# Re-timing the interleaved projection fillers across a row: rope, output-projection and input-transpose slots, an early first half of q 1, and the mask and rotation order

A Trainium2 kernel in raw Bass, reviewed for correctness before it was run.

## The reference

~~~python
import numpy as np
import jax
import jax.numpy as jnp
def _softmax(x, axis=-1):
    return jax.nn.softmax(x, axis=axis)
def _gelu(x):
    return jax.nn.gelu(x, approximate=True)
def _silu(x):
    return jax.nn.silu(x)
def _sigmoid(x):
    return jax.nn.sigmoid(x)
def _layernorm(x, axis=-1, eps=1e-05):
    m = jnp.mean(x, axis=axis, keepdims=True)
    v = jnp.var(x, axis=axis, keepdims=True)
    return (x - m) / jnp.sqrt(v + eps)
def _scatter_add(tgt, idx, src, axis=0):
    return tgt.at[idx].add(src)
def _segment_sum(src, seg, n):
    return jax.ops.segment_sum(src, seg, n)
kernel_name = 'mk_prb_d1_jaxref_r8_7d2ec1'
def setup_inputs(seed: int=0):
    np.random.seed(seed)
    _w = jnp.asarray
    def _L0_attn_setup():
        import jax, jax.numpy as jnp
        import numpy as np
        B, T, C = (2, 256, 256)
        N_HEAD, N_KV, HEAD_DIM = (32, 8, 64)
        REPEATS = N_HEAD // N_KV
        WINDOW = 128
        ROPE_BASE = 10000.0
        def _rope(q, k):
            D = q.shape[-1]
            inv_freq = 1.0 / ROPE_BASE ** (jnp.arange(0, D, 2, dtype=jnp.float32) / D)
            ang = jnp.arange(q.shape[2], dtype=jnp.float32)[:, None] * inv_freq[None, :]
            cos = jnp.concatenate([jnp.cos(ang), jnp.cos(ang)], axis=-1)
            sin = jnp.concatenate([jnp.sin(ang), jnp.sin(ang)], axis=-1)
            def rot_half(x):
                x1, x2 = jnp.split(x, 2, axis=-1)
                return jnp.concatenate([-x2, x1], axis=-1)
            def apply(x):
                return x * cos + rot_half(x) * sin
            return (apply(q), apply(k))
        key = jax.random.key(seed)
        ks = jax.random.split(key, 5)
        s = 0.02
        return {'x': jax.random.normal(ks[0], (B, T, C), jnp.float32), 'Wq': jax.random.normal(ks[1], (C, N_HEAD * HEAD_DIM), jnp.float32) * s, 'Wk': jax.random.normal(ks[2], (C, N_KV * HEAD_DIM), jnp.float32) * s, 'Wv': jax.random.normal(ks[3], (C, N_KV * HEAD_DIM), jnp.float32) * s, 'Wo': jax.random.normal(ks[4], (N_HEAD * HEAD_DIM, C), jnp.float32) * s}
    _L0_attn_in = _L0_attn_setup()
    def _L0_ffn_setup():
        import jax, jax.numpy as jnp
        import numpy as np
        HIDDEN = 256
        INTER = 1024
        SCALE = 64.0
        def fwht(x):
            orig_shape = x.shape
            n = orig_shape[-1]
            x = x.reshape(-1, n)
            h = 1
            while h < n:
                x = x.reshape(-1, n // (2 * h), 2, h)
                a, b = (x[:, :, 0, :], x[:, :, 1, :])
                x = jnp.stack([a + b, a - b], axis=2).reshape(-1, n)
                h *= 2
            return (x / jnp.sqrt(jnp.asarray(n, x.dtype))).reshape(orig_shape)
        key = jax.random.key(seed)
        ks = jax.random.split(key, 8)
        inp = jax.random.normal(ks[0], (4, 256, HIDDEN), dtype=jnp.float32)
        SU_ug = jnp.where(jax.random.bernoulli(ks[1], 0.5, (HIDDEN,)), 1.0, -1.0).astype(jnp.float32)
        SU_dp = jnp.where(jax.random.bernoulli(ks[2], 0.5, (INTER,)), 1.0, -1.0).astype(jnp.float32)
        Wscale_ug = jax.random.uniform(ks[3], (2 * INTER,), jnp.float32, 0.5, 1.5)
        Wscale_dp = jax.random.uniform(ks[4], (HIDDEN,), jnp.float32, 0.5, 1.5)
        W_up = jax.random.normal(ks[5], (INTER, HIDDEN), dtype=jnp.float32) * 0.02
        W_gate = jax.random.normal(ks[6], (INTER, HIDDEN), dtype=jnp.float32) * 0.02
        W_down = jax.random.normal(ks[7], (HIDDEN, INTER), dtype=jnp.float32) * 0.02
        return {'input': inp, 'SU_ug': SU_ug, 'SU_dp': SU_dp, 'Wscale_ug': Wscale_ug, 'Wscale_dp': Wscale_dp, 'W_up': W_up, 'W_gate': W_gate, 'W_down': W_down}
    _L0_ffn_in = _L0_ffn_setup()
    _d = {'L0_attn_x': _L0_attn_in['x'], 'L0_attn_Wq': _L0_attn_in['Wq'], 'L0_attn_Wk': _L0_attn_in['Wk'], 'L0_attn_Wv': _L0_attn_in['Wv'], 'L0_attn_Wo': _L0_attn_in['Wo'], 'L0_ffn_SU_ug': _L0_ffn_in['SU_ug'], 'L0_ffn_SU_dp': _L0_ffn_in['SU_dp'], 'L0_ffn_Wscale_ug': _L0_ffn_in['Wscale_ug'], 'L0_ffn_Wscale_dp': _L0_ffn_in['Wscale_dp'], 'L0_ffn_W_up': _L0_ffn_in['W_up'], 'L0_ffn_W_gate': _L0_ffn_in['W_gate'], 'L0_ffn_W_down': _L0_ffn_in['W_down']}
    _x0 = _d['L0_attn_x']
    _d['L0_attn_x'] = jax.random.normal(jax.random.fold_in(jax.random.key(seed), 1), (8, 512, 256), dtype=_x0.dtype)
    del _x0
    return _d
def reference(L0_attn_x, L0_attn_Wq, L0_attn_Wk, L0_attn_Wv, L0_attn_Wo, L0_ffn_SU_ug, L0_ffn_SU_dp, L0_ffn_Wscale_ug, L0_ffn_Wscale_dp, L0_ffn_W_up, L0_ffn_W_gate, L0_ffn_W_down):
    def _L0_attn_ref(x, Wq, Wk, Wv, Wo):
        import jax, jax.numpy as jnp
        import numpy as np
        B, T, C = (2, 256, 256)
        N_HEAD, N_KV, HEAD_DIM = (32, 8, 64)
        REPEATS = N_HEAD // N_KV
        WINDOW = 128
        ROPE_BASE = 10000.0
        def _rope(q, k):
            D = q.shape[-1]
            inv_freq = 1.0 / ROPE_BASE ** (jnp.arange(0, D, 2, dtype=jnp.float32) / D)
            ang = jnp.arange(q.shape[2], dtype=jnp.float32)[:, None] * inv_freq[None, :]
            cos = jnp.concatenate([jnp.cos(ang), jnp.cos(ang)], axis=-1)
            sin = jnp.concatenate([jnp.sin(ang), jnp.sin(ang)], axis=-1)
            def rot_half(x):
                x1, x2 = jnp.split(x, 2, axis=-1)
                return jnp.concatenate([-x2, x1], axis=-1)
            def apply(x):
                return x * cos + rot_half(x) * sin
            return (apply(q), apply(k))
        Bx, Tx, Cx = x.shape
        q = (x @ Wq).reshape(Bx, Tx, N_HEAD, HEAD_DIM).transpose(0, 2, 1, 3)
        k = (x @ Wk).reshape(Bx, Tx, N_KV, HEAD_DIM).transpose(0, 2, 1, 3)
        v = (x @ Wv).reshape(Bx, Tx, N_KV, HEAD_DIM).transpose(0, 2, 1, 3)
        q, k = _rope(q, k)
        qg = q.reshape(Bx, N_KV, REPEATS, Tx, HEAD_DIM)
        scale = 1.0 / jnp.sqrt(jnp.float32(HEAD_DIM))
        scores = jnp.einsum('bgrtd,bgsd->bgrts', qg, k) * scale
        i = jnp.arange(Tx)[:, None]
        j = jnp.arange(Tx)[None, :]
        allowed = (j <= i) & (i - j < WINDOW)
        scores = jnp.where(allowed, scores, -jnp.inf)
        attn = jax.nn.softmax(scores.astype(jnp.float32), axis=-1).astype(q.dtype)
        out = jnp.einsum('bgrts,bgsd->bgrtd', attn, v)
        out = out.reshape(Bx, N_HEAD, Tx, HEAD_DIM).transpose(0, 2, 1, 3).reshape(Bx, Tx, N_HEAD * HEAD_DIM)
        return out @ Wo
    def _L0_ffn_ref(input, SU_ug, SU_dp, Wscale_ug, Wscale_dp, W_up, W_gate, W_down):
        import jax, jax.numpy as jnp
        import numpy as np
        HIDDEN = 256
        INTER = 1024
        SCALE = 64.0
        def fwht(x):
            orig_shape = x.shape
            n = orig_shape[-1]
            x = x.reshape(-1, n)
            h = 1
            while h < n:
                x = x.reshape(-1, n // (2 * h), 2, h)
                a, b = (x[:, :, 0, :], x[:, :, 1, :])
                x = jnp.stack([a + b, a - b], axis=2).reshape(-1, n)
                h *= 2
            return (x / jnp.sqrt(jnp.asarray(n, x.dtype))).reshape(orig_shape)
        n = SU_ug.shape[0]
        x = input.reshape(-1, n)
        x = fwht(x * SU_ug) / SCALE
        x_up = x @ W_up.T * (Wscale_ug[:INTER] * SCALE)
        x_gate = x @ W_gate.T * (Wscale_ug[INTER:] * SCALE)
        x = jax.nn.silu(x_gate) * x_up
        x = fwht(x * SU_dp) / SCALE
        x = x @ W_down.T * (Wscale_dp * SCALE)
        return x.reshape(input.shape)
    x = L0_attn_x
    xn = _layernorm(x, axis=-1)
    x = x + _L0_attn_ref(xn, L0_attn_Wq, L0_attn_Wk, L0_attn_Wv, L0_attn_Wo) + _L0_ffn_ref(xn, L0_ffn_SU_ug, L0_ffn_SU_dp, L0_ffn_Wscale_ug, L0_ffn_Wscale_dp, L0_ffn_W_up, L0_ffn_W_gate, L0_ffn_W_down)
    return x
_drawn_inputs = setup_inputs
def setup_inputs(seed=0):
    import zlib
    import numpy as np
    out = dict(_drawn_inputs(seed))
    spreads = {}
    factors = {'L0_attn_Wq': 8.0, 'L0_attn_Wk': 8.0, 'L0_ffn_Wscale_ug': 3.958, 'L0_ffn_Wscale_dp': 5.499}
    for name, (base, spread) in spreads.items():
        noise = np.random.default_rng([zlib.crc32(name.encode()), seed]).standard_normal(out[name].shape)
        drawn = base * np.exp(spread * noise) if base else spread * noise
        out[name] = jnp.asarray(drawn.astype(out[name].dtype))
    for name, factor in factors.items():
        out[name] = (out[name] * factor).astype(out[name].dtype)
    return out
~~~

## The kernel before

This version passed the check below.

Parts that the change does not touch are left out, as marked.

~~~python
import concourse.bass as bass
from concourse import mybir
from contextlib import ExitStack
import itertools
def attention_and_ffn_block(
    nc: bass.Bass,
    x: bass.AP,
    wq: bass.AP,
    wk: bass.AP,
    wv: bass.AP,
    wo: bass.AP,
    su_in: bass.AP,
    su_mid: bass.AP,
    scale_gate_up: bass.AP,
    scale_down: bass.AP,
    w_gate_up: bass.AP,
    w_down: bass.AP,
    cos: bass.AP,
    sin: bass.AP,
    hadamard: bass.AP,
    identity: bass.AP,
    out: bass.AP,
):
# ... lines 24 to 26 left out
    ALU = mybir.AluOpType
    ACT = mybir.ActivationFunctionType
    AX = mybir.AxisListType
    P = 128
    BATCH, T, C = x.shape
    NH, NKV, D = 32, 8, 64
    HALF = D // 2
    REP = NH // NKV
    CT = C // P
    TT = T // P
    F = w_down.shape[0]
    FT = F // P
    STEPS = NKV * TT
    EPS = 1e-5
    MASKED = -3.0e38
    KV_PER_TILE = P // HALF
    SIDES = NKV // KV_PER_TILE
    ROPE_JOBS = [("k", 0), ("q", 0), ("q", 1), ("q", 2), ("q", 3), ("q", 4), ("k", 1), ("q", 5), ("q", 6), ("q", 7)]
    JOBS = len(ROPE_JOBS)
    K_STACKED = 4 * 16
    Q_STACKED = REP * 2 * 16
    def job(kind, n):
        return ROPE_JOBS.index((kind, n))
    NEXT = 1
    UNITS = STEPS // 2 + 1
    ROPE_SLOTS = {("q", 3, 0): (0, 2, 2), ("q", 4, 0): (4, 5, 6), ("k", 1, 0): (8, 9, 9), ("q", 5, 0): (10, 12, 12),
                  ("q", 6, 0): (14, 16, 16), ("q", 7, 0): (18, 20, 20), ("k", 0, NEXT): (25, 26, 26),
                  ("q", 0, NEXT): (28, 30, 30)}
    X_SLOTS = (23, 24)
    NORMALISED_SLOTS = (10, 12, 14, 16)
    WO_SLOTS = {TT * g + TT + 3 + 2 * part: (g, part) for g in range(1, NKV - 1) for part in range(2)}
    WO_SLOTS[22] = WO_SLOTS.pop(23)
    WO_SLOTS[24] = WO_SLOTS.pop(25)
    WO_SLOTS[32] = WO_SLOTS.pop(33)
    WO_SLOTS |= {6: (0, 0), 7: (0, 1), 33: (NKV - 1, 0)}
    LAST_WO_SLOTS = {n: what for n, what in WO_SLOTS.items() if n < 22}
    LAST_WO_SLOTS |= {23: (4, 0), 25: (4, 1), 27: (5, 0), 29: (5, 1), 31: (6, 0), 32: (6, 1), 33: (NKV - 1, 0)}
    WQ_SPLIT_IN_FFN = {2: 2, 6: 3}
    WQ_SPLIT_SLOT = {2: 4, 8: 5, 12: 6, 16: 7}
    WO_SPLIT_SLOT = {4 * g + 5: g for g in range(2, NKV - 1)} | {31: NKV - 1}
    def rope_jobs(b, n, stage):
        return [(kind, m, b + ahead) for (kind, m, ahead), slots in ROPE_SLOTS.items()
                if slots[stage] == n and b + ahead < BATCH]
    def fillers(b, n):
        found = []
        if n in X_SLOTS and b + 1 < BATCH:
            found.append(("x", b + 1, 0, X_SLOTS.index(n)))
        if n in (1, 3):
            found.append(("v", b, 0, 2 + n // 2))
        for part in range(2):
            found += [(kind, row, m, part) for kind, m, row in rope_jobs(b, n, part)]
        wo_slots = WO_SLOTS if b + 1 < BATCH else LAST_WO_SLOTS
        if n in wo_slots:
            found.append(("wo", b, *wo_slots[n]))
        return found
    HIDDEN_AFTER = {0: [0, 1], 1: [2, 3], 2: [4, 5], 3: [6, 7]}
    USES = [("x", 0, 0, 0), ("x", 0, 0, 1), ("k", 0, 0, 0), ("k", 0, 0, 1), ("q", 0, 0, 0), ("q", 0, 0, 1)]
    for b in range(BATCH):
        for n in range(4):
            for j in HIDDEN_AFTER[n]:
                if n in (1, 2) and j == HIDDEN_AFTER[n][0]:
                    USES += [("q", b, n, 0), ("gate", b, j, 0), ("q", b, n, 1), ("up", b, j, 0)]
                else:
                    USES += [("gate", b, j, 0), ("up", b, j, 0)]
                if b and j == 1:
                    USES.append(("wo", b - 1, NKV - 1, 1))
        USES += [("v", b, 0, 0), ("v", b, 0, 1)]
        for u in range(UNITS):
            if u == UNITS - 1:
                USES += fillers(b, 2 * u)
            if u:
                USES.append(("t", b, 2 * u - 2, 0))
            if u < UNITS - 1:
                USES += fillers(b, 2 * u)
            USES += fillers(b, 2 * u + 1)
    USES.append(("wo", BATCH - 1, NKV - 1, 1))
    TURN = {what: u for u, what in enumerate(USES)}
    assert len(TURN) == len(USES)
    FILLED = list(itertools.accumulate(what[0] != "t" for what in USES))
    def place(*what):
# ... lines 107 to 109 left out
    MASKS = masks_upto(STEPS - 1)
# ... lines 111 to 113 left out
    with ctx:
        def sb(name, shape, dt=fp32):
            return ctx.enter_context(nc.sbuf_tensor(name, shape, dt))
        def sem(name):
            return ctx.enter_context(nc.semaphore(name))
        with ExitStack() as prologue:
            wq_stage = prologue.enter_context(nc.sbuf_tensor("wq_stage", [P, 2, 2, CT, 2 * P], fp32))
            wo_stage = prologue.enter_context(nc.sbuf_tensor("wo_stage", [P, 2, 2, REP // 2, C], fp32))
            kv_stage = prologue.enter_context(nc.sbuf_tensor("kv_stage", [P, 2, CT, NKV * D], fp32))
# ... lines 123 to 130 left out
        wq_split_d = nc.dram_tensor("wq_split_d", [NKV, P, 2, CT, 2 * P], fp32).ap()
        wo_split_d = nc.dram_tensor("wo_split_d", [NKV, P, 2, REP // 2, C], fp32).ap()
# ... lines 133 to 151 left out
        with ExitStack() as prologue:
            gu_stage = prologue.enter_context(nc.sbuf_tensor("gu_stage", [P, CT, 2 * F], fp32))
# ... lines 154 to 175 left out
        S = ctx.enter_context(nc.psum_tensor("S", [P, 2, 2, 2, 2 * P], fp32))
        TR = ctx.enter_context(nc.psum_tensor("TR", [P, REP, P], fp32))
        O = ctx.enter_context(nc.psum_tensor("O", [P, 512], fp32))
        O_half = [O[:, 0:2 * P].rearrange("p (s m q) -> p s m q", s=2, m=2),
                  TR[:, 0:2, :].rearrange("p s (m q) -> p s m q", m=2)]
        PROJ = ctx.enter_context(nc.psum_tensor("PROJ", [P, 2, 512], fp32))
# ... lines 182 to 262 left out
        CONSTS = 3
        @block.sync
        def _(sp):
            tiles = lambda w: w.rearrange("(c p) n -> p c n", p=P)
            def load_wq(b, m):
# ... lines 268 to 273 left out
                if not b:
                    sp.dma_start(wq_stage[:, m % 2, 1, :, :], tiles(wq[:, m * 2 * P:(m + 1) * 2 * P])
                                 ).then_inc(wq_raw[m % 2], 16)
                else:
                    sp.dma_start(wq_ring[:, m % 2, :, :, :].bitcast(fp32), wq_split_d[m, :, :, :, :]).then_inc(wq_loaded[m % 2], 16)
            def save_wq(m):
                wait_apart(sp, "sp", wq_split, m + 1)
                sp.dma_start(wq_split_d[m, :, :, :, :], wq_ring[:, m % 2, :, :, :].bitcast(fp32)).then_inc(wq_saved[m % 2], 16)
            def load_wo(b, g):
# ... lines 283 to 288 left out
                if not b:
                    sp.dma_start(wo_stage[:, g % 2, 1, :, :], wo[g * 2 * P:(g + 1) * 2 * P, :].rearrange("(m p) c -> p m c", p=P)
                                 ).then_inc(wo_raw[g % 2], 16)
                else:
                    sp.dma_start(wo_ring[:, g % 2, :, :, :].bitcast(fp32), wo_split_d[g, :, :, :, :]).then_inc(wo_loaded[g % 2], 16)
            def save_wo(g):
# ... lines 295 to 314 left out
            save_wq(1)
            for b in range(BATCH):
                def stack_k(n):
                    side, j = divmod(n, KV_PER_TILE)
# ... lines 319 to 339 left out
                stack_k(1)
                if b + 1 < BATCH:
                    wait_apart(sp, "sp", acc_init, b + 1)
                    sp.dma_start(x_in[:, :, :], x[b + 1, :, :].rearrange("(t p) c -> p t c", p=P)
# ... lines 344 to 348 left out
                for n in range(2, NKV):
                    order = (stack_q, stack_k) if n == KV_PER_TILE else (stack_k, stack_q)
                    for stack in order:
                        stack(n)
                    if not b and n == 2:
                        save_wo(0)
                        save_wo(1)
                        save_wq(4)
                    if n == (2 if b else 3):
                        load_wq(b, 6)
                    if n >= 3:
# ... lines 360 to 364 left out
                    if n == 4:
                        load_wq(b, 7)
                    if 5 <= n <= 6 and b + 1 < BATCH:
                        load_wq(b + 1, n - 5)
                if not b:
                    save_wo(5)
                load_wo(b, 7)
                if b + 1 < BATCH:
                    if not b:
                        save_wo(6)
# ... lines 375 to 377 left out
                    load_wo(b + 1, 1)
                parts = [slice(0, 2), slice(2, 4)] if b + 1 < BATCH else [slice(0, 2), slice(2, 3), slice(3, 4)]
                for part, tiles_of_part in enumerate(parts):
                    wait_apart(sp, "sp", wo_added, (b + 1) * 2 * NKV + 2 * NKV - 1 + part)
                    sp.dma_start(out[b, :, :].rearrange("(t p) c -> p t c", p=P)[:, tiles_of_part, :],
                                 acc[:, tiles_of_part, :]).then_inc(out_stored, 16)
            sp.wait_ge(out_stored, 16 * (2 * BATCH + 2))
        @block.gpsimd
        def _(pool):
            pool.sem_inc(out_stored, 16)
            nc.gpsimd.memset(masked[:, :], MASKED).then_inc(const_done, 1)
            nc.gpsimd.memset(later_key[:, :, :], 1).then_inc(const_done, 1)
            pool.wait_ge(const_done, 2)
            nc.gpsimd.affine_select(out=later_key[:, :, :], in_=later_key[:, :, :], compare_op=ALU.is_gt,
                                    fill=0.0, base=0, pattern=[[0, REP], [1, P]],
                                    channel_multiplier=-1).then_inc(const_done, 1)
            pool.wait_ge(const_done, 3)
            nc.gpsimd.tensor_copy(diagonal_key[:, :, :], later_key[:, :, :]).then_inc(const_done, 1)
            pool.wait_ge(const_done, 4)
            nc.gpsimd.memset(diagonal_key[0:P // 2, :, P // 2:P], 0).then_inc(const_done, 1)
            def rotate(row, kind, n):
                if kind == "q" and n >= 2:
                    pool.wait_ge(*stacked(row, n - 2, q_stacked, Q_STACKED))
                elif kind == "q" and row:
                    pool.wait_ge(*stacked(row - 1, NKV + n - 2, q_stacked, Q_STACKED))
                if kind == "k" and (n or row):
                    prior, last = (row, KV_PER_TILE) if n else (row - 1, NKV)
                    for m in (2, 1):
                        pool.wait_ge(*stacked(prior, last - m, k_stacked, K_STACKED))
                pool.wait_ge(prod_done, row * 2 * JOBS + 2 * job(kind, n) + 2)
                y = qy[:, n % 2, :, :] if kind == "q" else ky[:, :, :]
                nc.gpsimd.tensor_tensor(y[:, 0, :], prod[:, 0, :], prod[:, 3, :], ALU.subtract
                                        ).then_inc(rotated, 1)
                nc.gpsimd.tensor_tensor(y[:, 1, :], prod[:, 2, :], prod[:, 1, :], ALU.add
                                        ).then_inc(rotated, 1)
            pool.wait_ge(wd_in, 16)
            for level in range(3):
                src, dst = wd_stage[level % 2], wd_stage[(level + 1) % 2]
                h = 1 << level
                v_src = src.rearrange("p (a two h c) -> p a two (h c)", two=2, h=h, c=C)
                v_dst = dst.rearrange("p (a two h c) -> p a two (h c)", two=2, h=h, c=C)
                if level:
                    pool.wait_ge(butterfly, 2 * level)
                nc.gpsimd.tensor_tensor(v_dst[:, :, 0, :], v_src[:, :, 0, :], v_src[:, :, 1, :], ALU.add
                                        ).then_inc(butterfly, 1)
                nc.gpsimd.tensor_tensor(v_dst[:, :, 1, :], v_src[:, :, 0, :], v_src[:, :, 1, :], ALU.subtract
                                        ).then_inc(butterfly, 1)
                if not level:
                    rotate(0, "k", 0)
            for b in range(BATCH):
                def normalise(n):
# ... lines 429 to 431 left out
                    nc.gpsimd.tensor_tensor(e, e, r, ALU.mult).then_inc(norm_done, 1)
                def mask(n):
                    wait_apart(pool, "pool", t_copied, b * STEPS + n + 1)
                    if n >= 4:
# ... lines 436 to 438 left out
                                            channel_multiplier=-1).then_inc(p_masked, 1)
                def value_step(i):
                    pool.wait_ge(v_done, b * TT + i + 1)
                    nc.gpsimd.tensor_tensor(v_step[:, i - 1, :], v_sb[:, i, :], v_sb[:, i - 1, :], ALU.subtract
                                            ).then_inc(v_stepped, 1)
                if not b:
                    rotate(b, "q", 0)
                rotate(b, "q", 1)
                pool.wait_ge(x_loaded, b * 16 + 16)
                wait_apart(pool, "pool", out_stored, 2 * b * 16 + 16)
                nc.gpsimd.tensor_copy(acc[:, :, :], x_in[:, :, :]).then_inc(acc_init, 1)
                rotate(b, "q", 2)
                for u in range(UNITS):
                    if u:
                        normalise(2 * u - 1)
                    if u < TT - 1:
                        value_step(u + 1)
                    for n in (2 * u - 2, 2 * u - 1):
                        for kind, m, row in rope_jobs(b, n, 2):
                            rotate(row, kind, m)
                    for n in (2 * u - 2, 2 * u - 1):
                        if n >= 0 and n % TT:
                            mask(n)
                    if u < UNITS - 1:
                        normalise(2 * u)
                for n in (2 * UNITS - 2, 2 * UNITS - 1):
                    for kind, m, row in rope_jobs(b, n, 2):
                        rotate(row, kind, m)
        @block.scalar
        def _(act):
            act.dma_start(had[:, :, :], hadamard.rearrange("s p n -> p s n")).then_inc(had_in, 16)
            act.dma_start(su_in_sb[:, :], su_in).then_inc(signs_in, 16)
            act.dma_start(su_mid_sb[:, :], su_mid).then_inc(signs_in, 16)
            act.dma_start(ident[:, :], identity).then_inc(ident_in, 16)
            act.dma_start(scale_gu_sb[:, :], scale_gate_up).then_inc(consts_in, 16)
            act.dma_start(rope_sb[:, 0, :], cos).then_inc(consts_in, 16)
            act.dma_start(rope_sb[:, 1, :], sin).then_inc(consts_in, 16)
            def deviation(row):
                act.wait_ge(var_done, row + 1)
                nc.scalar.activation(std[:, :], var_eps[:, :], ACT.Sqrt).then_inc(std_done, 1)
            def load_table(function):
                nc.scalar.activation(spare[:, :], ident[:, 0:1], function)
            def x_high(row, c):
                bank, filled = place("x", row, 0, c)
                act.wait_ge(proj_ready, filled)
# ... lines 484 to 504 left out
            fold_high(1)
            x_high(0, 0)
            x_high(0, 1)
            wq_high(0)
            for n in range(CT, CT * 4):
# ... lines 510 to 518 left out
            for b in range(BATCH):
# ... lines 520 to 523 left out
                def silu(j):
                    bank, filled = place("gate", b, j, 0)
                    act.wait_ge(proj_ready, filled)
                    if j >= 1:
# ... lines 528 to 570 left out
                        wv_high()
                    if not b and j in WQ_SPLIT_IN_FFN:
                        wq_high(WQ_SPLIT_IN_FFN[j])
                h_high(FT - 1)
                if b + 1 < BATCH:
                    deviation(b + 1)
                load_table(ACT.Exp)
                v_copy(0)
                v_copy(1)
                def read_values(n):
                    for kind, row, m, part in fillers(b, n):
                        if kind == "v":
                            v_copy(part)
                for u in range(UNITS):
                    for n in (2 * u, 2 * u + 1):
                        if not b and n in WQ_SPLIT_SLOT:
                            wq_high(WQ_SPLIT_SLOT[n])
                    next_input = 2 * u == X_SLOTS[1] and b + 1 < BATCH
                    if next_input:
                        x_high(b + 1, 0)
                    if u >= 2:
                        o_copy(u - 2)
                    if u:
                        t_copy(2 * u - 2)
                        t_copy(2 * u - 1)
                    if next_input:
                        x_high(b + 1, 1)
                    if u < UNITS - 1:
                        exps(2 * u)
                    read_values(2 * u)
                    if u < UNITS - 1:
                        exps(2 * u + 1)
                    if u == UNITS - 1 and b + 1 < BATCH:
                        load_table(ACT.Silu)
                    read_values(2 * u + 1)
                    if not b and 2 * u + 1 in WO_SPLIT_SLOT:
                        wo_high(WO_SPLIT_SLOT[2 * u + 1])
                    if u == UNITS - 1:
                        o_copy(u - 1)
        @block.vector
        def _(dve):
            def low(dst, full, high):
                return nc.vector.tensor_tensor(dst, full, high.bitcast(fp32), ALU.subtract)
            def low_scaled(dst, full, high):
# ... lines 615 to 617 left out
            def row_stats(row):
# ... lines 619 to 626 left out
                dve.wait_ge(moments_done, row + 1)
                nc.vector.tensor_scalar(var_eps[:, :], moments[:, :, 1], EPS, None, ALU.add).then_inc(var_done, 1)
            def row_rstd(row):
                dve.wait_ge(std_done, row + 1)
                nc.vector.reciprocal(rstd[:, :], std[:, :]).then_inc(rstd_done, 1)
            def row_normalised(row, t):
                dve.wait_ge(rstd_done, row + 1)
                nc.vector.tensor_scalar(xn[:, t, :], x_in[:, t, :], moments[:, t, 0:1], rstd[:, t:t + 1],
                                        ALU.subtract, ALU.mult).then_inc(xn_done, 1)
            def x_low(row, c):
                bank, _ = place("x", row, 0, c)
                dve.wait_ge(xt_hi_done, row * CT + c + 1)
                low(xt_p[1][:, c, :], PROJ[:, bank, :], xt_p[0][:, c, :]).then_inc(xt_done, 1)
            def products(row, kind, n, part):
                j = job(kind, n)
                bank, filled = place(kind, row, n, part)
                if part == 0 and (j or row):
                    dve.wait_ge(rotated, (row * JOBS + j) * 2)
                dve.wait_ge(proj_ready, filled)
# ... lines 646 to 648 left out
            def o_low(row, pair, a):
                i = 2 * pair % TT
                dve.wait_ge(o_copied, row * STEPS + 2 * pair + 2 - a)
                low(o_half(1, i, a), O_half[a].rearrange("p s m q -> p m s q"), o_half(0, i, a)
                    ).then_inc(tr_read if a else o_split, 1)
            def wq_low(m):
                dve.wait_ge(wq_hi_done, m + 1)
                low_scaled(wq_ring[:, m % 2, 1, :, :], wq_stage[:, m % 2, 1, :, :], wq_ring[:, m % 2, 0, :, :]
                           ).then_inc(wq_split, 1)
            def wo_low(g):
                dve.wait_ge(wo_hi_done, g + 1)
                low(wo_ring[:, g % 2, 1, :, :], wo_stage[:, g % 2, 1, :, :], wo_ring[:, g % 2, 0, :, :]
                    ).then_inc(wo_split, 1)
            def wo_add(row, g, part):
                bank, filled = place("wo", row, g, part)
                k = 2 * g + part
                dve.wait_ge(proj_ready, filled)
# ... lines 666 to 682 left out
            dve.wait_ge(signs_in, 2 * 16)
            nc.vector.tensor_scalar(su_in_sb[:, :], su_in_sb[:, :], float(C) ** -0.5, None, ALU.mult).then_inc(su_done, 1)
            nc.vector.tensor_scalar(su_mid_sb[:, :], su_mid_sb[:, :], float(F) ** -0.5, None, ALU.mult).then_inc(su_done, 1)
            dve.wait_ge(su_done, 2)
            dve.wait_ge(w_hi, 1)
# ... lines 688 to 690 left out
            for c in range(CT):
                x_low(0, c)
            wq_low(0)
            fold_low(2)
            fold_low(3)
            dve.wait_ge(consts_in, CONSTS * 16)
            products(0, "k", 0, 0)
            products(0, "k", 0, 1)
            fold_low(4)
            fold_low(5)
            products(0, "q", 0, 0)
            products(0, "q", 0, 1)
            fold_low(6)
            fold_low(7)
# ... lines 705 to 719 left out
            for b in range(BATCH):
                def hidden(j):
                    bank, filled = place("up", b, j, 0)
                    if j >= 2:
                        dve.wait_ge(h_split, b * FT + j - 1)
# ... lines 725 to 732 left out
                def fold(n):
                    wait_apart(dve, "dve", s_ready, b * STEPS + n + 1)
                    own = s_heads(n, 1)
                    if n % TT:
                        diagonal = S[:, n % 2, :, :, P // 2:P].rearrange("p b h (o k) -> p (b h) o k", o=1
                                                                         ).to_broadcast([P, REP, 2, P // 2])
                        nc.vector.copy_predicated(own.rearrange("p r (a k) -> p r a k", a=2),
                                                  diagonal_key[:, :, :].rearrange("p r (a k) -> p r a k", a=2), diagonal
                                                  ).then_inc(s_folded, 1)
                    else:
                        nothing = masked[:, :].rearrange("p (a k) -> p a k", a=1).to_broadcast([P, REP, P])
                        nc.vector.copy_predicated(own, later_key[:, :, :], nothing).then_inc(s_folded, 1)
# ... lines 745 to 749 left out
                def inverse_sum(n):
                    dve.wait_ge(exp_done, b * STEPS + n + 1)
                    nc.vector.reciprocal(rinv[:, n % 2, :], rowsum[:, n % 2, :]).then_inc(rinv_done, 1)
                for j in HIDDEN_AFTER[0]:
                    if j:
                        h_low(j - 1)
                    hidden(j)
                    if b and not j:
                        o_low(b - 1, STEPS // 2 - 1, 1)
                        o_low(b - 1, STEPS // 2 - 1, 0)
                    elif b:
                        wo_add(b - 1, NKV - 1, 1)
                if not b:
                    wq_low(1)
                    for n in range(FT // 2):
                        wd_scale(n)
                for j in range(2, FT):
                    n = j // 2
                    if j in (2, 4):
                        products(b, "q", n, 0)
                        if not b and j == 2:
                            wd_low(0)
                        h_low(j - 1)
                        products(b, "q", n, 1)
                    else:
                        h_low(j - 1)
                    hidden(j)
                    if not b:
                        if j in (2, 3, 5):
                            wd_low(j // 2 + j % 2)
                        if j == 4:
                            wv_low()
                        if j in (5, 6):
                            wo_low(j - 5)
                        if j in WQ_SPLIT_IN_FFN:
                            wq_low(WQ_SPLIT_IN_FFN[j])
                h_low(FT - 1)
                if b + 1 < BATCH:
                    row_stats(b + 1)
                dve.wait_ge(down_done, (b + 1) * FT)
                dve.wait_ge(acc_init, b + 1)
                nc.vector.tensor_tensor(acc[:, :, :], S4[:, :, 0:C], acc[:, :, :], ALU.add).then_inc(ffn_added, 1)
                dve.wait_ge(ffn_added, b + 1)
                for u in range(UNITS):
                    if u:
                        inverse_sum(2 * u - 1)
                    next_input = 2 * u == X_SLOTS[1] and b + 1 < BATCH
                    if next_input:
                        x_low(b + 1, 0)
                    if u < UNITS - 1:
                        fold(2 * u)
                    if u >= 2:
                        o_low(b, u - 2, 1)
                    if u < UNITS - 1:
                        fold_max(2 * u)
                    if u >= 2:
                        o_low(b, u - 2, 0)
                    if next_input:
                        x_low(b + 1, 1)
                    if u < UNITS - 1:
                        fold(2 * u + 1)
                        fold_max(2 * u + 1)
                    for n in (2 * u, 2 * u + 1):
                        if not b and n in WQ_SPLIT_SLOT:
                            wq_low(WQ_SPLIT_SLOT[n])
                    if u < UNITS - 1:
                        inverse_sum(2 * u)
                    for n in (2 * u, 2 * u + 1):
                        if n == 1 and b + 1 < BATCH:
                            row_rstd(b + 1)
                        if n in NORMALISED_SLOTS and b + 1 < BATCH:
                            row_normalised(b + 1, NORMALISED_SLOTS.index(n))
                        if b == BATCH - 1 and n == 2 * UNITS - 1:
                            o_low(b, u - 1, 1)
                            o_low(b, u - 1, 0)
                        for kind, row, m, part in fillers(b, n):
                            if kind == "wo":
                                wo_add(row, m, part)
                            elif kind in ("q", "k"):
                                products(row, kind, m, part)
                    if not b and 2 * u + 1 in WO_SPLIT_SLOT:
                        wo_low(WO_SPLIT_SLOT[2 * u + 1])
            for t in range(2):
                bank, filled = place("wo", BATCH - 1, NKV - 1, 1)
                dve.wait_ge(proj_ready, filled + t)
                if not t:
                    dve.wait_ge(wo_added, (BATCH + 1) * 2 * NKV - 2)
                nc.vector.tensor_tensor(acc[:, 2 + t, :], PROJ[:, (bank + t) % 2, 0:C], acc[:, 2 + t, :], ALU.add
                                        ).then_inc(wo_added, 1)
        @block.tensor
        def _(pe):
            def three(dst, lhs, rhs, first=True, last=True):
                nc.tensor.matmul(dst, lhs[0], rhs[0], start=first, stop=False)
                nc.tensor.matmul(dst, lhs[0], rhs[1], start=False, stop=False)
                return nc.tensor.matmul(dst, lhs[1], rhs[0], start=False, stop=last)
            def has_read(u):
                what, row, n, part = USES[u]
                if what == "wo":
                    return wo_added, (row + 1) * 2 * NKV + 2 * n + part + 1
                if what == "x":
# ... lines 850 to 852 left out
                if what == "v":
                    return v_done, row * TT + part + 1
                if what == "gate":
                    return silu_done, row * FT + n + 1
                if what == "up":
                    return h_done, row * FT + n + 1
                return prod_done, row * 2 * JOBS + 2 * job(what, n) + part + 1
# ... lines 860 to 870 left out
            def project(row, kind, n, part):
                dst = bank(kind, row, n, part)
                pe.wait_ge(xt_done, row * CT + CT)
                if kind == "q":
                    u = row * NKV + n
                    w, col = [wq_ring[:, n % 2, a, :, :] for a in range(2)], part * P
                    if not row:
                        pe.wait_ge(wq_split, n + 1)
                    else:
                        pe.wait_ge(wq_loaded[n % 2], 16 * ((u - NKV) // 2 + 1))
                else:
                    w, col = wk_p, (2 * n + part) * P
                for c in range(CT):
# ... lines 884 to 886 left out
            def project_out(row, g, part, apart=False):
                dst = bank("wo", row, g, part)
                pe.wait_ge(o_split, (row * STEPS + TT * g) // 2 + part + 1)
                if not row:
                    pe.wait_ge(wo_split, g + 1)
                else:
                    pe.wait_ge(wo_loaded[g % 2], 16 * (((row - 1) * NKV + g) // 2 + 1))
                for t in range(2):
                    to = dst[:, t * C:(t + 1) * C]
                    if apart and t:
                        last.then_inc(proj_ready, 1)
                        u = TURN["wo", row, g, part]
                        pe.wait_ge(*has_read(u - 1))
                        to = PROJ[:, (u + 1) % 2, 0:C]
# ... lines 901 to 938 left out
            for b in range(BATCH):
# ... lines 940 to 947 left out
                def hidden(name, j):
                    col = (2 * j + (name == "up")) * P
                    dst = bank(name, b, j, 0)
                    if not b:
# ... lines 952 to 965 left out
                def scores(n):
# ... lines 967 to 972 left out
                    HP = P // 2
# ... lines 974 to 976 left out
                    for slot in range(2):
                        for a, col, block, blocks in pieces:
                            for half in range(2):
                                rows = slice(half * D, (half + 1) * D)
                                dst = S[a * HP:(a + 1) * HP, n % 2, half, slot, :].rearrange("p (c k) -> p c k", c=4)
                                at = col // HP
                                step = 2 if blocks == 2 and a == 0 else 1
                                last = nc.tensor.matmul(dst[:, at:at + (blocks - 1) * step + 1:step, :],
                                                        q_stack[rows, g % 2, slot, i * P + a * HP:i * P + (a + 1) * HP],
# ... lines 986 to 988 left out
                def transposes(n):
                    pe.wait_ge(norm_done, b * STEPS + n + 1)
                    if n % 2 == 0:
                        dst = bank("t", b, n, 0).rearrange("p (r q) -> p r q", r=REP)
                    else:
                        dst = TR[:, :, :]
                        if n > 1:
# ... lines 996 to 1000 left out
                HP = P // 2
# ... lines 1002 to 1028 left out
                def values_other(row, pair):
                    pe.wait_ge(pv_begun, row * STEPS // 2 + pair + 1)
                    for s in range(2):
                        g, i = divmod(2 * pair + s, TT)
                        heads = slice(g * D, (g + 1) * D)
                        for odd in range(2):
                            for a in range(2):
                                if a or i:
                                    last = nc.tensor.matmul(O_half[a][odd * D:(odd + 1) * D, s, :, :],
                                                            v_sb[side(1 - a), i - (not a), heads],
                                                            pt_sb[side(1 - a), (2 * pair + s) % 4, odd:REP:2, side(a)],
                                                            start=False, stop=s == 1)
                    last.then_inc(pv_done, 2)
                for n in range(4):
                    for j in HIDDEN_AFTER[n]:
                        alternate = n in (1, 2) and j == HIDDEN_AFTER[n][0]
                        for part, name in enumerate(("gate", "up")):
                            if alternate and part and b:
                                down(j - 2, range(TT // 2))
                            if alternate:
                                project(b, "q", n, part)
                            hidden(name, j)
                            if b and not j and name == "gate":
                                values_own(b - 1, STEPS // 2 - 1)
                                values_other(b - 1, STEPS // 2 - 1)
                        if b and j == 1:
                            project_out(b - 1, NKV - 1, 1)
                        if j >= 2:
                            down(j - 2, range(TT // 2, TT) if alternate and b else range(TT))
                    if not b and not n:
                        down_weights()
                down(FT - 2)
                values(0)
                down(FT - 1)
                values(1)
                pe.wait_ge(ffn_added, b + 1)
                def fill(n):
                    for kind, row, m, part in fillers(b, n):
                        if kind == "wo":
                            project_out(row, m, part)
                        elif kind == "x":
                            transposed_x(row, part)
                        elif kind == "v":
                            values(part)
                        else:
                            project(row, kind, m, part)
                for u in range(UNITS):
                    if u < UNITS - 1:
# ... lines 1077 to 1084 left out
                        fill(2 * u + 1)
                    else:
                        values_other(b, u - 2)
                        fill(2 * u)
                        transposes(2 * u - 2)
                        transposes(2 * u - 1)
                        if b == BATCH - 1:
                            values_own(b, u - 1)
                            values_other(b, u - 1)
                        fill(2 * u + 1)
                    if 1 <= u < UNITS - 1:
                        values_own(b, u - 1)
            project_out(BATCH - 1, NKV - 1, 1, apart=True)
def kernel(**inputs):
    import numpy as np
# ... lines 1100 to 1102 left out
    NH, NKV, D, T = 32, 8, 64, 512
    C = a["L0_attn_x"].shape[2]
    F = a["L0_ffn_W_down"].shape[1]
    H, REP, FT = D // 2, NH // NKV, F // 128
# ... lines 1107 to 1113 left out
    inv_freq = (f4(1.0) / f4(10000.0) ** (np.arange(0, D, 2, dtype=f4) / f4(D))).astype(f4)
    angle = (np.arange(T, dtype=f4)[:, None] * inv_freq[None, :]).astype(f4)
    cos = np.tile(np.cos(angle).astype(f4).T, (4, 1))
    sin = np.tile(np.sin(angle).astype(f4).T, (4, 1))
# ... lines 1118 to 1120 left out
    named = {
        "x": a["L0_attn_x"], "wq": wq, "wk": wk, "wv": a["L0_attn_Wv"], "wo": a["L0_attn_Wo"],
        "su_in": a["L0_ffn_SU_ug"].reshape(-1, 128).T, "su_mid": a["L0_ffn_SU_dp"].reshape(-1, 128).T, "scale_gate_up": scale_gate_up,
        "scale_down": a["L0_ffn_Wscale_dp"].reshape(1, C), "w_gate_up": gate_up, "w_down": a["L0_ffn_W_down"].T,
# ... lines 1125 to 1129 left out
    for name, v in named.items():
        v = np.ascontiguousarray(v)
        arrays[name] = v
        args.append(nc.dram_tensor(name, v.shape, mybir.dt.from_np(v.dtype), kind="ExternalInput").ap())
    shape = a["L0_attn_x"].shape
    args.append(nc.dram_tensor("out", shape, mybir.dt.float32, kind="ExternalOutput").ap())
# ... lines 1136 to 1139 left out
~~~

## The change

The change evens out the work placed between attention steps. The next row's input transposes, its k 0 projection and the second half of its q 0 projection move a slot or two earlier, and the first half of its q 1 projection moves into slot 32 of the current row, out of the next row's FFN. Output projections are repacked around these, and their adds for even slots run before the reciprocal of the row sum. In unit 2 the Pool engine runs its masks between the two halves of the q 3 rotation, so the value matmuls get their inputs sooner.

~~~diff
--- before.py
+++ after.py
@@ -49,17 +49,14 @@
         return ROPE_JOBS.index((kind, n))
     NEXT = 1
     UNITS = STEPS // 2 + 1
     ROPE_SLOTS = {("q", 3, 0): (0, 2, 2), ("q", 4, 0): (4, 5, 6), ("k", 1, 0): (8, 9, 9), ("q", 5, 0): (10, 12, 12),
-                  ("q", 6, 0): (14, 16, 16), ("q", 7, 0): (18, 20, 20), ("k", 0, NEXT): (25, 26, 26),
-                  ("q", 0, NEXT): (28, 30, 30)}
-    X_SLOTS = (23, 24)
+                  ("q", 6, 0): (14, 16, 16), ("q", 7, 0): (18, 21, 21), ("k", 0, NEXT): (24, 25, 25),
+                  ("q", 0, NEXT): (28, 29, 29), ("q", 1, NEXT): (32, None, None)}
+    X_SLOTS = (21, 23)
     NORMALISED_SLOTS = (10, 12, 14, 16)
-    WO_SLOTS = {TT * g + TT + 3 + 2 * part: (g, part) for g in range(1, NKV - 1) for part in range(2)}
-    WO_SLOTS[22] = WO_SLOTS.pop(23)
-    WO_SLOTS[24] = WO_SLOTS.pop(25)
-    WO_SLOTS[32] = WO_SLOTS.pop(33)
-    WO_SLOTS |= {6: (0, 0), 7: (0, 1), 33: (NKV - 1, 0)}
+    WO_SLOTS = {6: (0, 0), 7: (0, 1), 11: (1, 0), 13: (1, 1), 15: (2, 0), 17: (2, 1), 19: (3, 0), 20: (3, 1), 22: (4, 0), 23: (4, 1),
+                26: (5, 0), 27: (5, 1), 30: (6, 0), 31: (6, 1), 33: (NKV - 1, 0)}
     LAST_WO_SLOTS = {n: what for n, what in WO_SLOTS.items() if n < 22}
     LAST_WO_SLOTS |= {23: (4, 0), 25: (4, 1), 27: (5, 0), 29: (5, 1), 31: (6, 0), 32: (6, 1), 33: (NKV - 1, 0)}
     WQ_SPLIT_IN_FFN = {2: 2, 6: 3}
     WQ_SPLIT_SLOT = {2: 4, 8: 5, 12: 6, 16: 7}
@@ -68,24 +65,26 @@
         return [(kind, m, b + ahead) for (kind, m, ahead), slots in ROPE_SLOTS.items()
                 if slots[stage] == n and b + ahead < BATCH]
     def fillers(b, n):
         found = []
-        if n in X_SLOTS and b + 1 < BATCH:
-            found.append(("x", b + 1, 0, X_SLOTS.index(n)))
         if n in (1, 3):
             found.append(("v", b, 0, 2 + n // 2))
         for part in range(2):
             found += [(kind, row, m, part) for kind, m, row in rope_jobs(b, n, part)]
         wo_slots = WO_SLOTS if b + 1 < BATCH else LAST_WO_SLOTS
         if n in wo_slots:
             found.append(("wo", b, *wo_slots[n]))
+        if n in X_SLOTS and b + 1 < BATCH:
+            found.append(("x", b + 1, 0, X_SLOTS.index(n)))
         return found
     HIDDEN_AFTER = {0: [0, 1], 1: [2, 3], 2: [4, 5], 3: [6, 7]}
     USES = [("x", 0, 0, 0), ("x", 0, 0, 1), ("k", 0, 0, 0), ("k", 0, 0, 1), ("q", 0, 0, 0), ("q", 0, 0, 1)]
     for b in range(BATCH):
         for n in range(4):
             for j in HIDDEN_AFTER[n]:
-                if n in (1, 2) and j == HIDDEN_AFTER[n][0]:
+                if b and j == 2:
+                    USES += [("gate", b, j, 0), ("q", b, n, 1), ("up", b, j, 0)]
+                elif n in (1, 2) and j == HIDDEN_AFTER[n][0]:
                     USES += [("q", b, n, 0), ("gate", b, j, 0), ("q", b, n, 1), ("up", b, j, 0)]
                 else:
                     USES += [("gate", b, j, 0), ("up", b, j, 0)]
                 if b and j == 1:
@@ -394,9 +393,9 @@
             pool.wait_ge(const_done, 3)
             nc.gpsimd.tensor_copy(diagonal_key[:, :, :], later_key[:, :, :]).then_inc(const_done, 1)
             pool.wait_ge(const_done, 4)
             nc.gpsimd.memset(diagonal_key[0:P // 2, :, P // 2:P], 0).then_inc(const_done, 1)
-            def rotate(row, kind, n):
+            def rotate(row, kind, n, between=None):
                 if kind == "q" and n >= 2:
                     pool.wait_ge(*stacked(row, n - 2, q_stacked, Q_STACKED))
                 elif kind == "q" and row:
                     pool.wait_ge(*stacked(row - 1, NKV + n - 2, q_stacked, Q_STACKED))
@@ -407,8 +406,10 @@
                 pool.wait_ge(prod_done, row * 2 * JOBS + 2 * job(kind, n) + 2)
                 y = qy[:, n % 2, :, :] if kind == "q" else ky[:, :, :]
                 nc.gpsimd.tensor_tensor(y[:, 0, :], prod[:, 0, :], prod[:, 3, :], ALU.subtract
                                         ).then_inc(rotated, 1)
+                if between:
+                    between()
                 nc.gpsimd.tensor_tensor(y[:, 1, :], prod[:, 2, :], prod[:, 1, :], ALU.add
                                         ).then_inc(rotated, 1)
             pool.wait_ge(wd_in, 16)
             for level in range(3):
@@ -452,14 +453,19 @@
                     if u:
                         normalise(2 * u - 1)
                     if u < TT - 1:
                         value_step(u + 1)
-                    for n in (2 * u - 2, 2 * u - 1):
-                        for kind, m, row in rope_jobs(b, n, 2):
-                            rotate(row, kind, m)
-                    for n in (2 * u - 2, 2 * u - 1):
-                        if n >= 0 and n % TT:
-                            mask(n)
+                    def masks():
+                        for n in (2 * u - 2, 2 * u - 1):
+                            if n >= 0 and n % TT:
+                                mask(n)
+                    if u == 2:
+                        rotate(b, "q", 3, masks)
+                    else:
+                        for n in (2 * u - 2, 2 * u - 1):
+                            for kind, m, row in rope_jobs(b, n, 2):
+                                rotate(row, kind, m)
+                        masks()
                     if u < UNITS - 1:
                         normalise(2 * u)
                 for n in (2 * UNITS - 2, 2 * UNITS - 1):
                     for kind, m, row in rope_jobs(b, n, 2):
@@ -584,18 +590,16 @@
                 for u in range(UNITS):
                     for n in (2 * u, 2 * u + 1):
                         if not b and n in WQ_SPLIT_SLOT:
                             wq_high(WQ_SPLIT_SLOT[n])
-                    next_input = 2 * u == X_SLOTS[1] and b + 1 < BATCH
-                    if next_input:
-                        x_high(b + 1, 0)
+                    for c in range(CT):
+                        if u == X_SLOTS[c] // 2 + 1 and b + 1 < BATCH:
+                            x_high(b + 1, c)
                     if u >= 2:
                         o_copy(u - 2)
                     if u:
                         t_copy(2 * u - 2)
                         t_copy(2 * u - 1)
-                    if next_input:
-                        x_high(b + 1, 1)
                     if u < UNITS - 1:
                         exps(2 * u)
                     read_values(2 * u)
                     if u < UNITS - 1:
@@ -765,9 +769,10 @@
                         wd_scale(n)
                 for j in range(2, FT):
                     n = j // 2
                     if j in (2, 4):
-                        products(b, "q", n, 0)
+                        if not b or n > 1:
+                            products(b, "q", n, 0)
                         if not b and j == 2:
                             wd_low(0)
                         h_low(j - 1)
                         products(b, "q", n, 1)
@@ -792,27 +797,28 @@
                 dve.wait_ge(ffn_added, b + 1)
                 for u in range(UNITS):
                     if u:
                         inverse_sum(2 * u - 1)
-                    next_input = 2 * u == X_SLOTS[1] and b + 1 < BATCH
-                    if next_input:
-                        x_low(b + 1, 0)
                     if u < UNITS - 1:
                         fold(2 * u)
                     if u >= 2:
                         o_low(b, u - 2, 1)
+                    for c in range(CT):
+                        if u == X_SLOTS[c] // 2 + 1 and b + 1 < BATCH:
+                            x_low(b + 1, c)
                     if u < UNITS - 1:
                         fold_max(2 * u)
                     if u >= 2:
                         o_low(b, u - 2, 0)
-                    if next_input:
-                        x_low(b + 1, 1)
                     if u < UNITS - 1:
                         fold(2 * u + 1)
                         fold_max(2 * u + 1)
                     for n in (2 * u, 2 * u + 1):
                         if not b and n in WQ_SPLIT_SLOT:
                             wq_low(WQ_SPLIT_SLOT[n])
+                    for kind, row, m, part in fillers(b, 2 * u):
+                        if kind == "wo":
+                            wo_add(row, m, part)
                     if u < UNITS - 1:
                         inverse_sum(2 * u)
                     for n in (2 * u, 2 * u + 1):
                         if n == 1 and b + 1 < BATCH:
@@ -822,9 +828,9 @@
                         if b == BATCH - 1 and n == 2 * UNITS - 1:
                             o_low(b, u - 1, 1)
                             o_low(b, u - 1, 0)
                         for kind, row, m, part in fillers(b, n):
-                            if kind == "wo":
+                            if kind == "wo" and n % 2:
                                 wo_add(row, m, part)
                             elif kind in ("q", "k"):
                                 products(row, kind, m, part)
                     if not b and 2 * u + 1 in WO_SPLIT_SLOT:
@@ -1044,9 +1050,9 @@
                         alternate = n in (1, 2) and j == HIDDEN_AFTER[n][0]
                         for part, name in enumerate(("gate", "up")):
                             if alternate and part and b:
                                 down(j - 2, range(TT // 2))
-                            if alternate:
+                            if alternate and (part or not b or n > 1):
                                 project(b, "q", n, part)
                             hidden(name, j)
                             if b and not j and name == "gate":
                                 values_own(b - 1, STEPS // 2 - 1)
~~~

## The check

The check is the build for the chip, then a run in the instruction-level simulator with its race detector on. The run must end, and the outputs must be finite and agree with the reference within bounds. The ways it can end:

A. it passes
B. a data race: two accesses to the same memory (SBUF, PSUM or DRAM) that nothing orders, a PSUM bank conflict among them
C. a semaphore race: a wait that different increments can meet, or an increment or clear that is not ordered with a wait and can change what the wait sees
D. deadlock or hang: instructions wait on each other for ever, whether the build finds the cycle, the simulator stops, or the run times out
E. NaN or inf turns up in an output or on the way
F. wrong values: finite, but they differ from the reference by more than the check allows
G. a read of memory that was never written or still holds another tile's data, or an access out of bounds
H. the build refuses the kernel: no space, an operand or instruction that the hardware rules do not allow, or a check of the builder such as low-precision accumulation
I. the chip stops the program with an error

## The review, before the run

**PROJ banks and `proj_ready`.** Banks and counts come from `USES` through `TURN` and `FILLED`, so the list must match the TensorE order.
- `fill` walks the same `fillers` list, so moving "x" to the end moves both sides.
- For `b and j == 2` the list is gate 2, q 1 part 1, up 2. TensorE agrees through `if alternate and (part or not b or n > 1)`.
- DVE skips the same part with `if not b or n > 1`. Row 0 keeps its own q 1 part 0.
- Each key appears once, so the `TURN` assertion holds. `None` in the new slot tuple never equals an `n`.

**Bank order in the changed units.**
- Unit 10: t18, wo(3,1), q7p1, x0.
- Unit 11: t20, wo(4,0), wo(4,1), x1.
- Unit 12: t22, k0p0, k0p1.
- Unit 16: q1p0, t30, wo(7,0).

Each use waits for the reader two uses back.
- x0 waits for the add of wo(3,1), in DVE unit 10.
- wo(4,0) waits for `x_low(b+1, 0)`, early in DVE unit 11.
- x1 waits for the add of wo(4,0), after `fold_max(23)`.
- t22 waits for the add of wo(4,1), at the end of DVE unit 11.
- wo(7,0) waits for the product of q1p0. That needs q 0 rotated, which Pool does in unit 15.

None of these points forward.

**Tightest cycle candidate: slot 24.** k0p0 needs both `xt_done` counts, and `x_low(b+1, 1)` now sits behind `o_low(b, 10, 1)` in DVE unit 12. That needs `o_copy(10)`, hence `values_other(b, 10)` ahead of `fill(24)` on TensorE.

Those TensorE lines are not shown, but the passing version fixes the order. Its `fill(24)` held x1 and wo(4,1), and wo(4,1) reused the bank of t22. ScalarE copied t22 out only after `o_copy(10)`, so `values_other` already preceded `fill(24)`. The new `x_high` calls head ScalarE units 11 and 12 and wait only for TensorE work of units 10 and 11.

**`xt_p` overwrite.** Its last reader in row b is q7p1, in slot 21. x0 follows it in that slot, and `x_high` waits for x0's `proj_ready` count, so the reads are finished. `x_low` follows `xt_hi_done`.

**Output projection.** Pair p is split in unit p+2. wo(4,1), wo(5,1) and wo(6,1) need pairs 9, 11 and 13, split in units 11, 13 and 15, the same units as slots 23, 27 and 31. `o_low(..., 0)` runs before anything in DVE that waits for those fills. wo(0,1) in slot 7 already had this timing.

The adds stay monotone in (g, part), so `wo_added` counts still match. Row 0 weight splits for g = 4, 5, 6 end in units 10, 12 and 14, before slots 22, 26 and 30. Each `o_copy(p)` comes a unit or more after the projection of pair p−2. The last row still has every (g, part) once.

**Early q 1.** `load_wq(b + 1, 1)` is issued by the sync engine at n = 6, behind q7p1. The wait is 16·(4b+1) on `wq_loaded[1]`, the first odd load of that row. `prod` is guarded by `rotated`, and products keep the `ROPE_JOBS` order, so `prod_done` still lines up.

**Rotation and masks.** Only q 3 has rotation slot 2, so the special case at u = 2 drops nothing. Masks 2 and 3 need `t_copied`, which depends on `normalise(3)`, issued earlier, and not on q 3 being rotated. DVE's q 4 product waits for both increments. k 0 now rotates in Pool unit 13 and needs k 6 and k 7 stacked; with a two-deep key stack, which is not shown, k 7 follows scores(23) of unit 11.

**Numerics.** Operands and accumulation order are unchanged.

**Least trust:** the unit 11–12 chain of `x_high`, `x_low`, `o_low` and the slot 24 projection, since parts of it are omitted.

A 85%, B 4%, C 2%, D 6%, E 0.5%, F 1.5%, G 0.5%, H 0.5%, I 0%

Forecast: A

## The result

The version passed the check.

## An earlier try

An earlier version of this change failed with a data race:

~~~text
RaceCondition: Single-core race (core 0)
READ(o_hi) without proper synchronization with prior op WRITE(o_hi) which is Activation instruction #175, but this READ is only synchronized with Activation instructions through #174.
Prior Instruction I-4037 : ACT Activation out=[dt.float32r@o_hi_set:[[1024, 128], [512, 2], [128, 2], [1, 64]]] in=[dt.float32@O_set:[[512, 128], [64, 2], [128, 2], [1, 64]], 0, 1, 0] func=ActivationFunctionType.Copy  update:S[o_copied]++1
Current Instruction I-11704 :  PE Matmult wait:S[wo_split]>=4 out=[dt.float32@PROJ_set:[[1024, 128], [1, 256]]] in=[dt.float32r@wo_ring_set+1024:[[2048, 128], [1, 256]], dt.float32r@o_hi_set:[[1024, 128], [1, 128]]] start_tensor_calc=True stop_tensor_calc=False tile_size=(128, 128) tile_position=(0, 0) 
~~~

From that version to this one:

~~~diff
--- before.py
+++ after.py
@@ -44,23 +44,23 @@
     ROPE_JOBS = [("k", 0), ("q", 0), ("q", 1), ("q", 2), ("q", 3), ("q", 4), ("k", 1), ("q", 5), ("q", 6), ("q", 7)]
     JOBS = len(ROPE_JOBS)
     K_STACKED = 4 * 16
     Q_STACKED = REP * 2 * 16
     def job(kind, n):
         return ROPE_JOBS.index((kind, n))
     NEXT = 1
     UNITS = STEPS // 2 + 1
     ROPE_SLOTS = {("q", 3, 0): (0, 2, 2), ("q", 4, 0): (4, 5, 6), ("k", 1, 0): (8, 9, 9), ("q", 5, 0): (10, 12, 12),
-                  ("q", 6, 0): (14, 16, 16), ("q", 7, 0): (18, 19, 19), ("k", 0, NEXT): (24, 25, 25),
+                  ("q", 6, 0): (14, 16, 16), ("q", 7, 0): (18, 21, 21), ("k", 0, NEXT): (24, 25, 25),
                   ("q", 0, NEXT): (28, 29, 29), ("q", 1, NEXT): (32, None, None)}
     X_SLOTS = (21, 23)
     NORMALISED_SLOTS = (10, 12, 14, 16)
-    WO_SLOTS = {6: (0, 0), 7: (0, 1), 11: (1, 0), 13: (1, 1), 15: (2, 0), 17: (2, 1), 20: (3, 0), 21: (3, 1), 22: (4, 0), 23: (4, 1),
+    WO_SLOTS = {6: (0, 0), 7: (0, 1), 11: (1, 0), 13: (1, 1), 15: (2, 0), 17: (2, 1), 19: (3, 0), 20: (3, 1), 22: (4, 0), 23: (4, 1),
                 26: (5, 0), 27: (5, 1), 30: (6, 0), 31: (6, 1), 33: (NKV - 1, 0)}
     LAST_WO_SLOTS = {n: what for n, what in WO_SLOTS.items() if n < 22}
     LAST_WO_SLOTS |= {23: (4, 0), 25: (4, 1), 27: (5, 0), 29: (5, 1), 31: (6, 0), 32: (6, 1), 33: (NKV - 1, 0)}
     WQ_SPLIT_IN_FFN = {2: 2, 6: 3}
     WQ_SPLIT_SLOT = {2: 4, 8: 5, 12: 6, 16: 7}
     WO_SPLIT_SLOT = {4 * g + 5: g for g in range(2, NKV - 1)} | {31: NKV - 1}
     def rope_jobs(b, n, stage):
         return [(kind, m, b + ahead) for (kind, m, ahead), slots in ROPE_SLOTS.items()
                 if slots[stage] == n and b + ahead < BATCH]
@@ -809,30 +809,33 @@
                         fold_max(2 * u)
                     if u >= 2:
                         o_low(b, u - 2, 0)
                     if u < UNITS - 1:
                         fold(2 * u + 1)
                         fold_max(2 * u + 1)
                     for n in (2 * u, 2 * u + 1):
                         if not b and n in WQ_SPLIT_SLOT:
                             wq_low(WQ_SPLIT_SLOT[n])
+                    for kind, row, m, part in fillers(b, 2 * u):
+                        if kind == "wo":
+                            wo_add(row, m, part)
                     if u < UNITS - 1:
                         inverse_sum(2 * u)
                     for n in (2 * u, 2 * u + 1):
                         if n == 1 and b + 1 < BATCH:
                             row_rstd(b + 1)
                         if n in NORMALISED_SLOTS and b + 1 < BATCH:
                             row_normalised(b + 1, NORMALISED_SLOTS.index(n))
                         if b == BATCH - 1 and n == 2 * UNITS - 1:
                             o_low(b, u - 1, 1)
                             o_low(b, u - 1, 0)
                         for kind, row, m, part in fillers(b, n):
-                            if kind == "wo":
+                            if kind == "wo" and n % 2:
                                 wo_add(row, m, part)
                             elif kind in ("q", "k"):
                                 products(row, kind, m, part)
                     if not b and 2 * u + 1 in WO_SPLIT_SLOT:
                         wo_low(WO_SPLIT_SLOT[2 * u + 1])
             for t in range(2):
                 bank, filled = place("wo", BATCH - 1, NKV - 1, 1)
                 dve.wait_ge(proj_ready, filled + t)
                 if not t:
~~~

## Which parts matter

Each of these was run through the same check:

- the change without its part at lines 53 to 73 (from `("q", 6, 0): (14, 16, 16), ("q", 7, 0): (18, 20, 20), ("k", 0, NEXT): `) of the kernel before: was refused by the build ("AssertionError:  /   line 1147, in kernel: attention_and_ffn_block(nc, *args) /   line 108, in attention_and_ffn_block: assert len(TURN) == len(USES)")
- the change without its part at lines 411 to 590 (from `nc.gpsimd.tensor_tensor(y[:, 1, :], prod[:, 2, :], prod[:, 1, :], ALU.`) of the kernel before: deadlocked ("DeadlockException: Deadlock detected! / simulate(): machine quiescent with 21 timeline(s) still parked — deadlock: /   core 0 I-11784: parked on SemWait { wait: SyncWait { sync_type: semaphore, id: 147, ant_name: Some("xt_done"), wait_mode: sem_ge_imm, wait_value: Some(3), wait_reg: None }, receive_overhead_ns: 12 }")

## Why

**Output halves in `o_hi`, the place that decided the earlier try.** Take pair p = 2g + part. Up to pair 14, ScalarE copies it by `o_copy(u - 2)` in unit p+2, and DVE splits it with `o_low(b, u - 2, 0)` in the same unit. Pair 15 is copied in unit 16 too, by `o_copy(u - 1)`. TensorE waits for that split with `pe.wait_ge(o_split, (row * STEPS + TT * g) // 2 + part + 1)`.

The write pattern in the race report steps 1024 elements per partition: two blocks of 512, each with room for four tiles of 128. Since `i = 2 * pair % TT`, pair p+2 lands on the bytes of pair p. Up to p = 12 the copy of p+2 is issued in unit p+4, so the projection belongs in unit p+2 or p+3. In the last row pair 13 is projected in slot 32, in the same unit 16 as the copy of pair 15, but TensorE issues that projection before pair 15's value matmuls.

The new `WO_SLOTS` keep to this:
- (3,0), pair 6, slot 19: unit 9 = p+3.
- (3,1), pair 7, slot 20: unit 10 = p+3.
- (4,0), (5,0), (6,0) at 22, 26, 30: p+3.
- (4,1), (5,1), (6,1) at 23, 27, 31, and (7,0) at 33: p+2.

The earlier try had (3,0) in slot 20, which is unit 10 = p+4. The report fits. `wo_split>=4` is g = 3 of row 0, `wo_ring_set+1024` is an odd g, and the read starts at tile 0, so part 0. The write is an even pair's half from `O_set`. Pair 6's own copy is covered by `o_split`, so the unordered write must be the copy of pair 8, also issued in unit 10. Nothing shown makes that copy wait for the projection. One unit earlier, the projection precedes the value matmuls of pair 8 in TensorE order, and those raise `pv_done`. The wait inside `o_copy` is left out above; the earlier race and this pass agree with a wait on `pv_done`.

**PROJ banks.** `fillers` feeds `USES`, TensorE and DVE, so bank turns follow one order. In row 0 the uses run x0, t20, wo(4,0). So wo(4,0) needs x0's reader, which at row 1, c = 0 is `xt_done` = 3.

The run without the part at 411 to 590 stopped on `wait_value: Some(3)` for `xt_done`. That build keeps `next_input = 2 * u == X_SLOTS[1]` on ScalarE, and with `X_SLOTS[1]` = 23 it is never true. The later `x_high(b + 1, 1)` is gone too. So `x_high` is never issued for row 1.

In code order, `x_low(b + 1, 0)` stands in DVE unit 11 behind `dve.wait_ge(xt_hi_done, ...)`, and wo(4,0) stands in TensorE slot 22 of the same unit. TensorE waits for DVE, and DVE waits for a ScalarE step that does not exist. That the parked instruction is wo(4,0) is inferred from the value. The full version calls `x_high` and `x_low` at `u == X_SLOTS[c] // 2 + 1`, units 11 and 12.

**`xt_p`.** Slot 21 holds q7 part 1 and then x0, because "x" is now appended last. `x_high` waits for x0's `proj_ready` count, which includes q7 part 1. With "x" first, ScalarE could overwrite the operand under q7 part 1 (not run).

**Early q 1.** `USES`, the DVE guard `if not b or n > 1` and the TensorE guard `(part or not b or n > 1)` drop the same use. Kept in `USES`, the key would appear twice and the `TURN` assertion would stop the build; kept in TensorE or DVE alone, it would shift the shared counts (not run).

**What stays open.** The run without lines 53 to 73 restored the old "x" append beside the new one. Every "x" key from row 1 on then appeared twice and the `TURN` assertion fired, so it says nothing about the slots. The step from the earlier try also moved q7's slots and the even-slot adds; no run separates these. The mask and rotation order was never tested alone, because the deadlock run failed on the missing `x_high`.

## On a chip

The pass shows order and values in the simulator, not the speed the re-timing aims at. The Trainium skill's SBUF page says a VectorE instruction with two SBUF inputs contends with a GpSimd instruction that reads SBUF, so the gain from the reordered Pool work is open until it is timed on a chip; nothing shown measures it.

## The review in hindsight

The forecast was right. The deciding step on the riskiest buffer was "Each `o_copy(p)` comes a unit or more after the projection of pair p−2." That is exactly the condition the earlier try broke with (3,0) in slot 20. As written it does not hold in the last row, where pair 13 is projected in slot 32 and pair 15 is copied in the same unit 16; TensorE order covers that case, which the change leaves as it was.

The review stated it in one sentence, without a unit-by-unit list such as it gave to the bank turns. It then put "Least trust" on the unit 11–12 chain. The thin margin in `o_hi` deserved that place: most projections sit in the last unit allowed, so moving one of them a unit later puts it beside the overwriting copy.

The line "wo(4,0) waits for `x_low(b+1, 0)`" was also sound. The deadlock run stopped on an `xt_done` wait for 3, the value that dependency gives for row 1. The matching of `USES`, TensorE and DVE for the dropped q 1 part was checked in all three places, as it had to be.

## What to carry to other kernels

When filler work moves between slots, check both ends of the window for each buffer it reads: the unit that fills it and the unit that fills it again. A wait on the producer's count orders only the first end; in the earlier try one projection one unit too late raced with the next copy. When a slot number changes from even to odd, look for every comparison derived from it: a test such as `2 * u == X_SLOTS[1]` then never fires, and engines that wait for the skipped step wait for ever.
